# A change to a kernel

A Trainium2 kernel in raw Bass. Each change is traced through the code before it is run; then its result is given, and at the end why.

## The inputs

The reference program's inputs, by name, type and shape:

~~~text
x: float32 [16, 512, 512]
ctx_768: float32 [16, 512, 384]
L0_xattn_W_text: float32 [512, 512]
L0_xattn_b_text: float32 [512]
L0_xattn_W_audio: float32 [384, 512]
L0_xattn_b_audio: float32 [512]
L0_xattn_W_out: float32 [512, 512]
L0_xattn_b_out: float32 [512]
L0_xattn_g1: float32 [512]
L0_xattn_beta1: float32 [512]
L0_xattn_g2: float32 [512]
L0_xattn_beta2: float32 [512]
L0_xattn_g_out: float32 [512]
L0_xattn_beta_out: float32 [512]
~~~

## The kernel

This version passes the check below. Parts that the changes do not touch are left out, as marked.

~~~python
import concourse.bass as bass
from concourse import mybir
from contextlib import ExitStack
def cross_attention(nc, x_rows, x_cols, ctx_rows, ctx_cols, w_text, b_text, b_text_col, w_audio, w_audio_t, b_audio, b_audio_col,
                    w_out, b_out, g1, beta1, g2, beta2, g_out, beta_out, out):
    f32 = mybir.dt.float32
    f32r = mybir.dt.float32r
    ALU = mybir.AluOpType
    ACT = mybir.ActivationFunctionType
    AX = mybir.AxisListType
    P = 128
    BATCHES, _, ROWS_H = x_rows.shape
    H = w_out.shape[1]
    D = w_audio.shape[0]
    T = ROWS_H // H
    L = T * P
    KH = H // P
    KD = D // P
    assert T == 4 and KH == 4 and L == 512
    SCALE = float(H) ** -0.5
    EPS = 1e-5
    DMA = 16
    def done(b, per_batch, i):
        return b * per_batch + (i + 1)
    ctx = ExitStack()
    with ctx:
        def sb(name, shape, dt=f32):
            return ctx.enter_context(nc.sbuf_tensor(name, shape, dt))
        def sem(name):
            return ctx.enter_context(nc.semaphore(name))
        wt_hi, wt_lo = sb("wt_hi", [P, KH, H], f32r), sb("wt_lo", [P, KH, H], f32r)
        wa_hi, wa_lo = sb("wa_hi", [P, KD, H], f32r), sb("wa_lo", [P, KD, H], f32r)
# ... lines 33 to 36 left out
        G1, BETA1, G2, BETA2, BA, BT = range(6)
        bias_cols = sb("bias_cols", [P, 2, KH])
        ident = sb("ident", [P, P])
        ones = sb("ones", [P, P], f32r)
        consts = sb("consts", [P, 4, T])
        MINUS_HALF, EPSILON, ZERO, ONE = range(4)
        w_mean = sb("w_mean", [P, KD + KH + 2])
        xT_in, cT_in = sb("xT_in", [P, KH, L]), sb("cT_in", [P, KD, L])
        c_in = sb("c_in", [P, T, D])
        y = sb("y", [P, T, H])
        xT_hi, xT_lo = sb("xT_hi", [P, KH, L], f32r), sb("xT_lo", [P, KH, L], f32r)
        cT_hi, cT_lo = sb("cT_hi", [P, KD, L], f32r), sb("cT_lo", [P, KD, L], f32r)
        c_hi, c_lo = sb("c_hi", [P, T, D], f32r), sb("c_lo", [P, T, D], f32r)
        q_raw, k_raw = sb("q_raw", [P, KH, L]), sb("k_raw", [P, KH, L])
        work = sb("work", [P, T, L])
        squares = sb("squares", [P, KH, L])
        total_hi, total_lo = sb("total_hi", [P, L], f32r), sb("total_lo", [P, L], f32r)
        q_rstd, k_rstd = sb("q_rstd", [P, L]), sb("k_rstd", [P, L])
        qT_hi, qT_lo = sb("qT_hi", [P, KH, L], f32r), sb("qT_lo", [P, KH, L], f32r)
        kT_hi, kT_lo = sb("kT_hi", [P, KH, L], f32r), sb("kT_lo", [P, KH, L], f32r)
        pT_hi, pT_lo = sb("pT_hi", [P, T, L], f32r), sb("pT_lo", [P, T, L], f32r)
# ... lines 58 to 63 left out
        bank = [ctx.enter_context(nc.psum_tensor(f"bank{i}", [P, 512], f32)) for i in range(8)]
        A, B = bank[0:4], bank[4:8]
# ... lines 66 to 77 left out
        s_const = sem("constants_made")
# ... lines 79 to 89 left out
        s_chi, s_clo = sem("c_hi_made"), sem("c_lo_made")
        s_xres = sem("x_plus_res")
        class Side:
            def __init__(self, name, inT, in_hi, in_lo, w_hi, w_lo, chunks, raw, rstd, hi, lo, bias, g, beta):
                self.inT, self.in_hi, self.in_lo, self.w_hi, self.w_lo = inT, in_hi, in_lo, w_hi, w_lo
                self.chunks, self.raw, self.rstd, self.hi, self.lo = chunks, raw, rstd, hi, lo
                self.bias, self.g, self.beta = bias, g, beta
                self.product_made = sem(name + "_product")
                self.biased = sem(name + "_biased")
                self.squared = sem(name + "_squared")
                self.added = sem(name + "_squares_added")
                self.total_hi, self.total_lo = sem(name + "_total_hi"), sem(name + "_total_lo")
                self.summed = sem(name + "_summed")
                self.var_made = sem(name + "_var")
                self.rstd_made = sem(name + "_rstd")
                self.normed = sem(name + "_normed")
                self.affine = sem(name + "_affine")
                self.hi_made, self.lo_made = sem(name + "_hi"), sem(name + "_lo")
        audio = Side("audio", cT_in, cT_hi, cT_lo, wa_hi, wa_lo, KD, k_raw, k_rstd, kT_hi, kT_lo, 0, G2, BETA2)
        text = Side("text", xT_in, xT_hi, xT_lo, wt_hi, wt_lo, KH, q_raw, q_rstd, qT_hi, qT_lo, 1, G1, BETA1)
        s_smm, s_smax, s_sbias, s_exp = (
            sem("scores_product"), sem("scores_max"), sem("scores_bias"), sem("exp_made"))
        s_pinv = sem("p_inv_made")
        s_ptr, s_phi, s_plo = sem("pT_in_psum"), sem("pT_hi_made"), sem("pT_lo_made")
        s_pcmm, s_pchi, s_pclo = sem("p_ctx_product"), sem("pcT_hi_made"), sem("pcT_lo_made")
# ... lines 115 to 121 left out
        def _(sp):
            def load_xT(b):
                sp.dma_start(xT_in[:, :, :], x_cols[b, :, :]
                             .rearrange("p (c l) -> p c l", c=KH)).then_inc(s_xTin, DMA)
            def load_cT(b):
                sp.dma_start(cT_in[:, :, :], ctx_cols[b, :, :]
                             .rearrange("p (c l) -> p c l", c=KD)).then_inc(s_cTin, DMA)
            def load_c(b):
                sp.dma_start(c_in[:, :, :], ctx_rows[b, :, :]
                             .rearrange("p (t d) -> p t d", t=T)).then_inc(s_cin, DMA)
            def load_x(b):
                sp.dma_start(y[:, :, :], x_rows[b, :, :]
                             .rearrange("p (t h) -> p t h", t=T)).then_inc(s_xin, DMA)
            for inp, src, w, w_src, landed, w_landed, chunks in (
                    (cT_in, ctx_cols, wa_in, w_audio, s_cT0, s_wa, KD),
                    (xT_in, x_cols, wt_in, w_text, s_xT0, s_wt, KH)):
                for c in range(chunks):
                    sp.dma_start(w[:, c, :], w_src[c * P:(c + 1) * P, :]).then_inc(w_landed[c], DMA)
                    sp.dma_start(inp[:, c, :], src[0, :, c * L:(c + 1) * L]).then_inc(landed[c], DMA)
            sp.wait_ge(s_cTlo, KD)
            load_cT(1)
            sp.wait_ge(s_xTlo, KH)
            load_xT(1)
            sp.wait_ge(s_wvmm, KD)
            load_c(0)
            sp.wait_ge(s_resmm, 1)
            load_x(0)
            def step(b, next1=True, next2=True):
                if next2:
                    sp.wait_ge(s_xTlo, done(b + 1, KH, KH - 1))
                    load_xT(b + 2)
                    sp.wait_ge(s_cTlo, done(b + 1, KD, KD - 1))
                    load_cT(b + 2)
                if next1:
                    sp.wait_ge(s_clo, done(b, 1, 0))
                    load_c(b + 1)
                if not next1:
                    for t in range(T):
                        sp.wait_ge(s_yout, done(b, T, t))
                        sp.dma_start(out[b, :, t * H:(t + 1) * H], y[:, t, :]).then_inc(s_stored, DMA)
                    return
                sp.wait_ge(s_yout, done(b, T, T - 1))
                sp.dma_start(out[b, :, :].rearrange("p (t h) -> p t h", t=T), y[:, :, :]).then_inc(s_stored, DMA)
                sp.wait_ge(s_stored, DMA * (b + 1))
                load_x(b + 1)
            step(0)
            with sp.Fori(1, BATCHES - 2) as b:
                step(b)
            step(BATCHES - 2, next2=False)
            step(BATCHES - 1, next1=False, next2=False)
            sp.wait_ge(s_stored, DMA * (BATCHES - 1 + T))
        @block.tensor
        def _(pe):
            def product(psum, pairs, chunks, before_chunk=lambda k: None):
                for k in range(chunks):
                    before_chunk(k)
                    for n, (l, r) in enumerate(pairs):
                        last = nc.tensor.matmul(psum, l(k), r(k), start=(k == 0 and n == 0),
                                                stop=(k == chunks - 1 and n == len(pairs) - 1))
                return last
            def halves(t, left_hi, left_lo, right_hi, right_lo):
                rows = slice(t * P, (t + 1) * P)
                lh, ll = (lambda k: left_hi[:, k, rows]), (lambda k: left_lo[:, k, rows])
                rh, rl = (lambda k: right_hi[:, k, :]), (lambda k: right_lo[:, k, :])
                return [(lh, rh), (lh, rl), (ll, rh)]
            def tile_product(t, left_hi, left_lo, right_hi, right_lo, chunks, psum, before_chunk=lambda k: None):
                return product(psum, halves(t, left_hi, left_lo, right_hi, right_lo), chunks, before_chunk)
            def project_as_cut(side, banks, in_hi_made, in_lo_made, w_hi_made, w_lo_made):
                for k in range(side.chunks):
                    for n in range(3):
# ... lines 192 to 197 left out
                        for c in range(KH):
                            l, r = halves(c, side.w_hi, side.w_lo, side.in_hi, side.in_lo)[n]
                            last = nc.tensor.matmul(banks[c][:, :], l(k), r(k), start=(k == 0 and n == 0),
                                                    stop=(k == side.chunks - 1 and n == 2))
                            if k == side.chunks - 1 and n == 2:
                                last.then_inc(side.product_made, 1)
            def project(side, c):
                tile_product(c, side.w_hi, side.w_lo, side.in_hi, side.in_lo, side.chunks,
                             B[c][:, :]).then_inc(side.product_made, 1)
            def project_audio(b, reused=True):
                pe.wait_ge(s_cTlo, done(b, KD, KD - 1))
                for c in range(KH):
                    if reused:
                        pe.wait_ge(s_y, done(b - 2, T, c))
                    elif c == 0:
                        pe.wait_ge(s_wvlo, KD)
                    elif c == 3:
                        pe.wait_ge(s_res, 1)
                    project(audio, c)
            def project_text(b, chunks):
                pe.wait_ge(s_xTlo, done(b, KH, KH - 1))
                for c in chunks:
                    pe.wait_ge(audio.biased, done(b, KH, c))
                    project(text, c)
            def sum_partitions(side, b, psum):
                pe.wait_ge(side.total_lo, done(b, 1, 0))
                nc.tensor.matmul(psum, ones[:, :], total_hi[:, :], start=True, stop=False)
                nc.tensor.matmul(psum, ones[:, :], total_lo[:, :], start=False, stop=True).then_inc(side.summed, 1)
            def scores(b):
                pe.wait_ge(text.lo_made, done(b, KH, 0))
                def chunk(k):
                    pe.wait_ge(audio.lo_made, done(b, KH, k))
                    if k:
                        pe.wait_ge(text.lo_made, done(b, KH, k))
                for t in range(T):
                    tile_product(t, qT_hi, qT_lo, kT_hi, kT_lo, KH, A[t][:, :],
                                 chunk if t == 0 else lambda k: None).then_inc(s_smm, 1)
            def probs_t(b):
                pe.wait_ge(s_exp, done(b, T, T - 1))
                for j in range(T):
                    for t in range(T):
                        last = nc.tensor.transpose(A[j][:, t * P:(t + 1) * P], work[:, t, j * P:(j + 1) * P],
                                                   ident[:, :])
                    last.then_inc(s_ptr, 1)
            def probs_ctx(b, chunks):
                pe.wait_ge(s_clo, done(b, 1, 0))
                pe.wait_ge(s_plo, done(b, T, T - 1))
                for i in chunks:
                    d = slice(i * P, (i + 1) * P)
                    ch, cl = (lambda j: c_hi[:, j, d]), (lambda j: c_lo[:, j, d])
                    ph, pl = (lambda j: pT_hi[:, j, :]), (lambda j: pT_lo[:, j, :])
                    product(A[i][:, :], [(ch, ph), (cl, ph), (ch, pl)], T).then_inc(s_pcmm, 1)
            def output(b, next1):
                def chunk(k):
                    pe.wait_ge(s_pclo, done(b, KD, k))
                for t in range(T):
                    if next1:
                        pe.wait_ge(text.biased, done(b + 1, KH, t))
                    else:
                        pe.wait_ge(s_y, done(b - 1, T, t))
                    tile_product(t, pcT_hi, pcT_lo, wv_hi, wv_lo, KD, B[t][:, :],
                                 chunk if t == 0 else lambda k: None).then_inc(s_omm, 1)
            project_as_cut(audio, B, s_cThi, s_cTlo, s_wahi, s_walo)
            project_as_cut(text, A, s_xThi, s_xTlo, s_wthi, s_wtlo)
            pe.wait_ge(s_waT, DMA)
            pe.wait_ge(s_wo, DMA)
            for i in range(KD):
                pe.wait_ge(audio.biased, i + 1)
                for k in range(KH):
                    last = nc.tensor.matmul(B[i][:, :], waT_in[:, k, i * P:(i + 1) * P], wo_in[:, k, :],
                                            start=(k == 0), stop=(k == KH - 1))
                last.then_inc(s_wvmm, 1)
                if i == 1:
                    pe.wait_ge(s_ones, 1)
                    sum_partitions(audio, 0, B[3][:, :])
            sum_partitions(text, 0, A[3][:, :])
            pe.wait_ge(audio.var_made, 1)
            pe.wait_ge(s_bacols, 1)
            for k in range(KH):
                last = nc.tensor.matmul(B[3][:, :], ba_cols[:, k, 0:P], wo_in[:, k, :],
                                        start=(k == 0), stop=(k == KH - 1))
            last.then_inc(s_resmm, 1)
            pe.wait_ge(s_const, 5)
            def step(b, first=False, next1=True):
                scores(b)
                if next1:
                    project_audio(b + 1, reused=not first)
                probs_t(b)
                if next1:
                    project_text(b + 1, (0, 1))
                    pe.wait_ge(s_plo, done(b, T, T - 1))
                    sum_partitions(audio, b + 1, A[3][:, :])
                    project_text(b + 1, (2, 3))
                probs_ctx(b, (0, 1))
                if next1:
                    pe.wait_ge(audio.var_made, done(b + 1, 1, 0))
                    sum_partitions(text, b + 1, A[3][:, :])
                probs_ctx(b, (2,))
                output(b, next1)
            step(0, first=True)
            with pe.Fori(1, BATCHES - 1) as b:
                step(b)
            step(BATCHES - 1, next1=False)
        @block.scalar
        def _(act):
            def cut_xT(b, chunks):
                if 0 in chunks:
                    act.wait_ge(s_xTin, DMA * b)
                for c in chunks:
                    nc.scalar.activation(xT_hi[:, c, :], xT_in[:, c, :], ACT.Copy).then_inc(s_xThi, 1)
            def cut_cT(b):
                act.wait_ge(s_cTin, DMA * b)
                for c in range(KD):
                    nc.scalar.activation(cT_hi[:, c, :], cT_in[:, c, :], ACT.Copy).then_inc(s_cThi, 1)
            def first_hi(side, w, w_hi, w_col, landed, hi_made, w_hi_made):
                for c in range(side.chunks):
                    act.wait_ge(landed[c], DMA)
                    nc.scalar.activation(side.in_hi[:, c, :], side.inT[:, c, :], ACT.Copy).then_inc(hi_made, 1)
                    act.wait_ge(s_wmean, 2 * (w_col + c) + 2)
                    nc.scalar.activation(w_hi[:, c, :], w[:, c, :], ACT.Identity,
                                         bias=w_mean[:, w_col + c:w_col + c + 1]).then_inc(w_hi_made, 1)
            def cut_c(b):
                act.wait_ge(s_cin, DMA * (b + 1))
                nc.scalar.activation(c_hi[:, :, :], c_in[:, :, :], ACT.Copy).then_inc(s_chi, 1)
            def square(side, b, chunks):
                if side is text and 0 in chunks:
                    act.wait_ge(audio.total_lo, done(b, 1, 0))
                for c in chunks:
                    act.wait_ge(side.biased, done(b, KH, c))
                    nc.scalar.activation(squares[:, c, :], side.raw[:, c, :], ACT.Square).then_inc(side.squared, 1)
            def cut_total(side, b):
                act.wait_ge(side.added, done(b, 3, 2))
                nc.scalar.activation(total_hi[:, :], squares[:, 0, :], ACT.Copy).then_inc(side.total_hi, 1)
            def variance(side, b, psum):
                act.wait_ge(side.summed, done(b, 1, 0))
                nc.scalar.activation(side.rstd[:, :], psum[:, :], ACT.Identity, scale=1.0 / H,
                                     bias=consts[:, EPSILON, 0:1]).then_inc(side.var_made, 1)
            def affine(side, b, chunks=range(KH + 1)):
                for c in chunks:
                    if c < KH:
                        act.wait_ge(side.normed, done(b, KH, c))
                        nc.scalar.activation(side.raw[:, c, :], side.raw[:, c, :], ACT.Identity,
                                             scale=cols[:, side.g, c:c + 1],
                                             bias=cols[:, side.beta, c:c + 1]).then_inc(side.affine, 1)
                    if c:
                        act.wait_ge(side.affine, done(b, KH, c - 1))
                        nc.scalar.activation(side.hi[:, c - 1, :], side.raw[:, c - 1, :],
                                             ACT.Copy).then_inc(side.hi_made, 1)
            def exps(b, tiles):
                for t in tiles:
                    act.wait_ge(s_sbias, done(b, T, t))
                    nc.scalar.activation(work[:, t, :], A[t][:, :], ACT.Exp, scale=SCALE,
                                         bias=s_bias[:, t:t + 1],
                                         accum_out=p_sum[:, t:t + 1]).then_inc(s_exp, 1)
            def probs_hi(b):
                for j in range(T):
                    act.wait_ge(s_ptr, done(b, T, j))
                    nc.scalar.activation(pT_hi[:, j, :], A[j][:, :], ACT.Copy).then_inc(s_phi, 1)
            def probs_ctx_hi(b, i):
                act.wait_ge(s_pcmm, done(b, KD, i))
                nc.scalar.activation(pcT_hi[:, i, :], A[i][:, :], ACT.Copy).then_inc(s_pchi, 1)
            def norm_y(b, by_tile=False):
                for t in range(T):
                    if by_tile or t == 0:
                        act.wait_ge(s_ybias, done(b, 1, t))
                    nc.scalar.activation(y[:, t, :], y[:, t, :], ACT.Identity, scale=y_rstd[:, t:t + 1],
                                         bias=y_bias[:, t:t + 1]).then_inc(s_yn, 1)
            first_hi(audio, wa_in, wa_hi, 0, s_cT0, s_cThi, s_wahi)
            first_hi(text, wt_in, wt_hi, KD, s_xT0, s_xThi, s_wthi)
            square(audio, 0, range(KH))
            cut_total(audio, 0)
            square(text, 0, range(KH))
            act.wait_ge(s_const, 4)
            variance(audio, 0, B[3])
            cut_total(text, 0)
            affine(audio, 0)
            variance(text, 0, A[3])
            for i in range(KD):
                act.wait_ge(s_wvmm, i + 1)
                nc.scalar.activation(wv_hi[:, i, :], B[i][:, :], ACT.Copy).then_inc(s_wvhi, 1)
            affine(text, 0)
            cut_xT(1, range(KH))
            def step(b, first=False, next1=True, next2=True):
                if next1:
                    if not first:
                        act.wait_ge(s_omm, done(b - 1, T, T - 1))
                    cut_cT(b + 1)
                exps(b, (0,))
                if not first:
                    norm_y(b - 1)
                exps(b, (1,))
                cut_c(b)
                exps(b, (2, 3))
                if next1:
                    square(audio, b + 1, range(KH))
                probs_hi(b)
                if next1:
                    cut_total(audio, b + 1)
                    square(text, b + 1, (0, 1))
                    variance(audio, b + 1, A[3])
                    square(text, b + 1, (2,))
                    affine(audio, b + 1, (0, 1, 2))
                    square(text, b + 1, (3,))
                    affine(audio, b + 1, (3, 4))
                probs_ctx_hi(b, 0)
                if next2:
                    cut_xT(b + 2, (0, 1))
                if next1:
                    cut_total(text, b + 1)
                probs_ctx_hi(b, 1)
                if next2:
                    cut_xT(b + 2, (2, 3))
                if next1:
                    variance(text, b + 1, A[3])
                probs_ctx_hi(b, 2)
                if next1:
                    affine(text, b + 1)
            step(0, first=True)
            with act.Fori(1, BATCHES - 2) as b:
                step(b)
# ... lines 418 to 421 left out
        def _(dve):
            def f(ap):
                return ap.bitcast(f32)
            def row_mean(row, col, landed, landed_at):
                dve.wait_ge(landed, landed_at)
                nc.vector.reduce_sum(w_mean[:, col:col + 1], row, AX.X).then_inc(s_wmean, 1)
                dve.wait_ge(s_wmean, 2 * col + 1)
                nc.vector.tensor_scalar(w_mean[:, col:col + 1], w_mean[:, col:col + 1], -1.0 / H, None,
                                        ALU.mult).then_inc(s_wmean, 1)
# ... lines 431 to 447 left out
            def cut_xT(b, chunks):
                for c in chunks:
                    dve.wait_ge(s_xThi, done(b, KH, c))
                    nc.vector.tensor_tensor(xT_lo[:, c, :], xT_in[:, c, :], f(xT_hi[:, c, :]),
                                            ALU.subtract).then_inc(s_xTlo, 1)
            def cut_cT(b):
                for c in range(KD):
                    dve.wait_ge(s_cThi, done(b, KD, c))
                    nc.vector.tensor_tensor(cT_lo[:, c, :], cT_in[:, c, :], f(cT_hi[:, c, :]),
                                            ALU.subtract).then_inc(s_cTlo, 1)
            def cut_c(b):
                dve.wait_ge(s_chi, done(b, 1, 0))
                nc.vector.tensor_tensor(c_lo[:, :, :], c_in[:, :, :], f(c_hi[:, :, :]),
                                        ALU.subtract).then_inc(s_clo, 1)
            def add_bias(side, b, chunks, banks=B):
                for c in chunks:
                    dve.wait_ge(side.product_made, done(b, KH, c))
                    nc.vector.tensor_scalar(side.raw[:, c, :], banks[c][:, :],
                                            bias_cols[:, side.bias, c:c + 1], None,
                                            ALU.add).then_inc(side.biased, 1)
            def cut_total(side, b):
                dve.wait_ge(side.total_hi, done(b, 1, 0))
                nc.vector.tensor_tensor(total_lo[:, :], squares[:, 0, :], f(total_hi[:, :]),
                                        ALU.subtract).then_inc(side.total_lo, 1)
            def norm(side, b, c):
                if c == 0:
                    dve.wait_ge(side.rstd_made, done(b, 1, 0))
                nc.vector.tensor_tensor(side.raw[:, c, :], side.raw[:, c, :], side.rstd[:, :],
                                        ALU.mult).then_inc(side.normed, 1)
            def cut(side, b, c):
                dve.wait_ge(side.hi_made, done(b, KH, c))
                nc.vector.tensor_tensor(side.lo[:, c, :], side.raw[:, c, :], f(side.hi[:, c, :]),
                                        ALU.subtract).then_inc(side.lo_made, 1)
            def score_max(b, t):
                dve.wait_ge(s_smm, done(b, T, t))
                nc.vector.reduce_max(s_max[:, t:t + 1], A[t][:, :], AX.X).then_inc(s_smax, 1)
                dve.wait_ge(s_smax, done(b, T, t))
                nc.vector.tensor_scalar(s_bias[:, t:t + 1], s_max[:, t:t + 1], -SCALE, None,
                                        ALU.mult).then_inc(s_sbias, 1)
            def inverse_sums(b):
                dve.wait_ge(s_exp, done(b, T, T - 1))
                nc.vector.reciprocal(p_inv[:, :], p_sum[:, :]).then_inc(s_pinv, 1)
            def probs_lo(b):
                for j in range(T):
                    dve.wait_ge(s_phi, done(b, T, j))
                    nc.vector.tensor_tensor(pT_lo[:, j, :], A[j][:, :], f(pT_hi[:, j, :]),
                                            ALU.subtract).then_inc(s_plo, 1)
            def probs_ctx_lo(b, i):
                dve.wait_ge(s_pchi, done(b, KD, i))
                nc.vector.tensor_tensor(pcT_lo[:, i, :], A[i][:, :], f(pcT_hi[:, i, :]),
                                        ALU.subtract).then_inc(s_pclo, 1)
# ... lines 499 to 503 left out
            def output_rows(b, t):
                if t == 0:
                    dve.wait_ge(s_pinv, done(b, 1, 0))
                dve.wait_ge(s_xres, done(b, T, t))
                dve.wait_ge(s_omm, done(b, T, t))
                nc.vector.scalar_tensor_tensor(out=y[:, t, :], in0=B[t][:, :], scalar=p_inv[:, t:t + 1],
                                               in1=y[:, t, :], op0=ALU.mult, op1=ALU.add).then_inc(s_y, 1)
                dve.wait_ge(s_y, done(b, T, t))
                nc.vector.bn_stats(y_bn[:, t, :], y[:, t, :]).then_inc(s_ybn, 1)
                dve.wait_ge(s_walo, 1)
                dve.wait_ge(s_ybn, done(b, T, t))
                nc.vector.bn_aggr(y_mv[:, t, :], y_bn[:, t, :]).then_inc(s_ymv, 1)
            first_lo(audio, wa_in, 0, s_wa, s_cThi, s_cTlo, s_wahi, s_walo)
            first_lo(text, wt_in, KD, s_wt, s_xThi, s_xTlo, s_wthi, s_wtlo)
# ... lines 518 to 524 left out
            add_bias(text, 0, range(KH), A)
            dve.wait_ge(s_const, 4)
            nc.vector.tensor_copy(ones[:, :], consts[:, ONE, 0:1].broadcast_to([P, P])).then_inc(s_ones, 1)
            cut_total(audio, 0)
            nc.vector.tensor_copy(ba_cols, cols[:, BA, :].rearrange("p (c o) -> p c o", o=1)
                                  .broadcast_to([P, KH, P])).then_inc(s_bacols, 1)
            for c in range(KH):
                norm(audio, 0, c)
            cut_total(text, 0)
            for c in range(KH):
                cut(audio, 0, c)
            for c in range(KH):
# ... lines 537 to 539 left out
            for i in range(KD):
                dve.wait_ge(s_wvhi, i + 1)
                nc.vector.tensor_tensor(wv_lo[:, i, :], B[i][:, :], f(wv_hi[:, i, :]),
                                        ALU.subtract).then_inc(s_wvlo, 1)
            dve.wait_ge(s_rows, 3 * DMA)
            dve.wait_ge(s_resmm, 1)
            nc.vector.tensor_tensor(res_row[:, :], B[3][:, :], res_row[:, :], ALU.add).then_inc(s_res, 1)
            cut_xT(1, range(KH))
            def step(b, next1=True, next2=True):
                score_max(b, 0)
                if next1:
                    cut_cT(b + 1)
                score_max(b, 1)
                cut_c(b)
                score_max(b, 2)
                score_max(b, 3)
                inverse_sums(b)
                if next1:
                    add_bias(audio, b + 1, range(KH))
                probs_lo(b)
                if next1:
                    cut_total(audio, b + 1)
                    add_bias(text, b + 1, (0, 1, 2))
                    norm(audio, b + 1, 0)
                    norm(audio, b + 1, 1)
                    norm(audio, b + 1, 2)
                    add_bias(text, b + 1, (3,))
                    norm(audio, b + 1, 3)
                    for c in range(KH):
                        cut(audio, b + 1, c)
                probs_ctx_lo(b, 0)
                if next2:
                    cut_xT(b + 2, (0, 1))
                if next1:
                    cut_total(text, b + 1)
                probs_ctx_lo(b, 1)
                if next2:
                    cut_xT(b + 2, (2, 3))
                probs_ctx_lo(b, 2)
                if next1:
                    norm(text, b + 1, 0)
                    norm(text, b + 1, 1)
                    output_rows(b, 0)
                    norm(text, b + 1, 2)
                    cut(text, b + 1, 0)
                    norm(text, b + 1, 3)
                    output_rows(b, 1)
                    cut(text, b + 1, 1)
                    output_rows(b, 2)
                    cut(text, b + 1, 2)
                    cut(text, b + 1, 3)
                    output_rows(b, 3)
                else:
                    output_rows(b, 0)
                    for t in range(1, T):
                        output_rows(b, t)
                        scale_and_shift(b, t - 1)
                    scale_and_shift(b, T - 1)
# ... lines 598 to 603 left out
        def _(pool):
# ... lines 605 to 616 left out
            nc.gpsimd.affine_select(out=ident[:, :], in_=ident[:, :], compare_op=ALU.not_equal, fill=1.0,
                                    base=0, pattern=[[-1, P]], channel_multiplier=1).then_inc(s_const, 1)
            def add_squares(side, b, steps=(0, 1, 2)):
                for n in steps:
                    to, other = ((0, 1), (2, 3), (0, 2))[n]
                    if n < 2:
                        pool.wait_ge(side.squared, done(b, KH, other))
                    else:
                        pool.wait_ge(side.added, done(b, 3, 1))
                    nc.gpsimd.tensor_tensor(squares[:, to, :], squares[:, to, :], squares[:, other, :],
                                            ALU.add).then_inc(side.added, 1)
            def inverse_deviation(side, b):
                pool.wait_ge(side.var_made, done(b, 1, 0))
                nc.gpsimd.tensor_tensor(side.rstd[:, :], side.rstd[:, :],
                                        consts[:, MINUS_HALF, 0:1].broadcast_to([P, L]),
                                        ALU.pow).then_inc(side.rstd_made, 1)
            def add_residual(b, tiles):
                pool.wait_ge(s_xin, DMA * (b + 1))
                for t in tiles:
                    nc.gpsimd.tensor_tensor(y[:, t, :], y[:, t, :], res_row[:, :], ALU.add).then_inc(s_xres, 1)
            def norms(b, n, t):
                nc.gpsimd.tensor_tensor(y_var[:, t], y_mv[:, t, 1], consts[:, EPSILON, t], ALU.add).then_inc(s_yvar, 1)
                pool.wait_ge(s_yvar, done(b, 1, n))
                nc.gpsimd.tensor_tensor(y_rstd[:, t], y_var[:, t], consts[:, MINUS_HALF, t],
                                        ALU.pow).then_inc(s_yrs, 1)
                pool.wait_ge(s_yrs, done(b, 1, n))
                nc.gpsimd.tensor_tensor(y_mr[:, t], y_mv[:, t, 0], y_rstd[:, t], ALU.mult).then_inc(s_ymr, 1)
                pool.wait_ge(s_ymr, done(b, 1, n))
                nc.gpsimd.tensor_tensor(y_bias[:, t], consts[:, ZERO, t], y_mr[:, t],
                                        ALU.subtract).then_inc(s_ybias, 1)
            def finish(b):
                pool.wait_ge(s_ymv, done(b, T, T - 1))
                norms(b, 0, slice(0, T))
                for t in range(T):
                    pool.wait_ge(s_yn, done(b, T, t))
                    nc.gpsimd.tensor_tensor(y[:, t, :], y[:, t, :], go_row[:, :], ALU.mult).then_inc(s_yg, 1)
                    pool.wait_ge(s_yg, done(b, T, t))
                    nc.gpsimd.tensor_tensor(y[:, t, :], y[:, t, :], be_row[:, :], ALU.add).then_inc(s_yout, 1)
            def finish_last(b):
                for t in range(T):
                    pool.wait_ge(s_ymv, done(b, T, t))
                    norms(b, t, slice(t, t + 1))
            pool.wait_ge(s_const, 5)
            add_squares(audio, 0)
            add_squares(text, 0)
            inverse_deviation(audio, 0)
            inverse_deviation(text, 0)
            pool.wait_ge(s_res, 1)
            def step(b, first=False, next1=True):
                if not first:
                    finish(b - 1)
                if next1:
                    add_squares(audio, b + 1)
                add_residual(b, (0, 1))
                if next1:
                    inverse_deviation(audio, b + 1)
                    add_squares(text, b + 1, (0,))
                add_residual(b, (2, 3))
                if next1:
                    add_squares(text, b + 1, (1, 2))
                    inverse_deviation(text, b + 1)
# ... lines 678 to 682 left out
def kernel(**inputs):
# ... lines 684 to 687 left out
    P = 128
    x = _np.asarray(inputs["x"])
    c = _np.asarray(inputs["ctx_768"])
    def rows(a):
        n, r, d = a.shape
        return a.reshape(n, P, (r // P) * d)
    def columns(a):
        n, r, d = a.shape
        return a.reshape(n, P, r // P, d // P, P).transpose(0, 4, 3, 2, 1).reshape(n, P, (d // P) * r)
    def column(v):
        return v.reshape(-1, P).T
# ... lines 699 to 709 left out
    for name, a in given.items():
        a = _np.ascontiguousarray(a)
        arrays[f"in_{name}"] = a
        aps[name] = nc.dram_tensor(f"in_{name}", a.shape, _mybir.dt.from_np(a.dtype), kind="ExternalInput").ap()
    n, r, d = x.shape
    aps["out"] = nc.dram_tensor("out_rows", (n, P, (r // P) * d), _mybir.dt.float32, kind="ExternalOutput").ap()
# ... lines 716 to 719 left out
~~~

## The check

Each version is built for the chip and then run in the instruction-level simulator with its race detector on. The run must end, and the outputs must be finite and agree with the reference within bounds. A version can fail by a data race, a semaphore race, a deadlock, NaN or inf, wrong values, a read of memory that it has not written, or a refusal by the build. The simulator fills memory that was never written with NaN and refuses most reads of bytes that still belong to an earlier tile.

## Change 1, to the kernel above

~~~diff
--- before.py
+++ after.py
@@ -50,8 +50,7 @@
         q_raw, k_raw = sb("q_raw", [P, KH, L]), sb("k_raw", [P, KH, L])
         work = sb("work", [P, T, L])
         squares = sb("squares", [P, KH, L])
-        total_hi, total_lo = sb("total_hi", [P, L], f32r), sb("total_lo", [P, L], f32r)
-        q_rstd, k_rstd = sb("q_rstd", [P, L]), sb("k_rstd", [P, L])
+        diag_hi, diag_lo = sb("diag_hi", [P, T, P], f32r), sb("diag_lo", [P, T, P], f32r)
         qT_hi, qT_lo = sb("qT_hi", [P, KH, L], f32r), sb("qT_lo", [P, KH, L], f32r)
         kT_hi, kT_lo = sb("kT_hi", [P, KH, L], f32r), sb("kT_lo", [P, KH, L], f32r)
         pT_hi, pT_lo = sb("pT_hi", [P, T, L], f32r), sb("pT_lo", [P, T, L], f32r)
@@ -90,23 +89,27 @@
         s_chi, s_clo = sem("c_hi_made"), sem("c_lo_made")
         s_xres = sem("x_plus_res")
         class Side:
-            def __init__(self, name, inT, in_hi, in_lo, w_hi, w_lo, chunks, raw, rstd, hi, lo, bias, g, beta):
+            def __init__(self, name, inT, in_hi, in_lo, w_hi, w_lo, chunks, raw, hi, lo, bias, g, beta):
                 self.inT, self.in_hi, self.in_lo, self.w_hi, self.w_lo = inT, in_hi, in_lo, w_hi, w_lo
-                self.chunks, self.raw, self.rstd, self.hi, self.lo = chunks, raw, rstd, hi, lo
+                self.chunks, self.raw, self.hi, self.lo = chunks, raw, hi, lo
+                self.var, self.rstd = sb(name + "_var_eps", [P, T]), sb(name + "_rstd", [P, T])
+                self.rstd_hi, self.rstd_lo = sb(name + "_rstd_hi", [P, T], f32r), sb(name + "_rstd_lo", [P, T])
                 self.bias, self.g, self.beta = bias, g, beta
                 self.product_made = sem(name + "_product")
                 self.biased = sem(name + "_biased")
                 self.squared = sem(name + "_squared")
                 self.added = sem(name + "_squares_added")
-                self.total_hi, self.total_lo = sem(name + "_total_hi"), sem(name + "_total_lo")
                 self.summed = sem(name + "_summed")
-                self.var_made = sem(name + "_var")
-                self.rstd_made = sem(name + "_rstd")
+                self.var_made = sem(name + "_var_made")
+                self.rstd_made = sem(name + "_rstd_made")
+                self.rstd_hi_made, self.rstd_lo_made = sem(name + "_rstd_hi_made"), sem(name + "_rstd_lo_made")
+                self.diag_made = sem(name + "_diag_made")
+                self.spread = sem(name + "_rstd_spread")
                 self.normed = sem(name + "_normed")
                 self.affine = sem(name + "_affine")
                 self.hi_made, self.lo_made = sem(name + "_hi"), sem(name + "_lo")
-        audio = Side("audio", cT_in, cT_hi, cT_lo, wa_hi, wa_lo, KD, k_raw, k_rstd, kT_hi, kT_lo, 0, G2, BETA2)
-        text = Side("text", xT_in, xT_hi, xT_lo, wt_hi, wt_lo, KH, q_raw, q_rstd, qT_hi, qT_lo, 1, G1, BETA1)
+        audio = Side("audio", cT_in, cT_hi, cT_lo, wa_hi, wa_lo, KD, k_raw, kT_hi, kT_lo, 0, G2, BETA2)
+        text = Side("text", xT_in, xT_hi, xT_lo, wt_hi, wt_lo, KH, q_raw, qT_hi, qT_lo, 1, G1, BETA1)
         s_smm, s_smax, s_sbias, s_exp = (
             sem("scores_product"), sem("scores_max"), sem("scores_bias"), sem("exp_made"))
         s_pinv = sem("p_inv_made")
@@ -172,12 +175,14 @@
             sp.wait_ge(s_stored, DMA * (BATCHES - 1 + T))
         @block.tensor
         def _(pe):
-            def product(psum, pairs, chunks, before_chunk=lambda k: None):
+            def product(psum, pairs, chunks, before_chunk=lambda k: None, after_chunk=lambda k: None):
                 for k in range(chunks):
                     before_chunk(k)
                     for n, (l, r) in enumerate(pairs):
                         last = nc.tensor.matmul(psum, l(k), r(k), start=(k == 0 and n == 0),
                                                 stop=(k == chunks - 1 and n == len(pairs) - 1))
+                    if k < chunks - 1:
+                        after_chunk(k)
                 return last
             def halves(t, left_hi, left_lo, right_hi, right_lo):
                 rows = slice(t * P, (t + 1) * P)
@@ -201,9 +206,9 @@
                                                     stop=(k == side.chunks - 1 and n == 2))
                             if k == side.chunks - 1 and n == 2:
                                 last.then_inc(side.product_made, 1)
-            def project(side, c):
-                tile_product(c, side.w_hi, side.w_lo, side.in_hi, side.in_lo, side.chunks,
-                             B[c][:, :]).then_inc(side.product_made, 1)
+            def project(side, c, after_chunk=lambda k: None):
+                product(B[c][:, :], halves(c, side.w_hi, side.w_lo, side.in_hi, side.in_lo), side.chunks,
+                        after_chunk=after_chunk).then_inc(side.product_made, 1)
             def project_audio(b, reused=True):
                 pe.wait_ge(s_cTlo, done(b, KD, KD - 1))
                 for c in range(KH):
@@ -214,15 +219,23 @@
                     elif c == 3:
                         pe.wait_ge(s_res, 1)
                     project(audio, c)
-            def project_text(b, chunks):
+            def project_text(b, c, after_chunk=lambda k: None):
                 pe.wait_ge(s_xTlo, done(b, KH, KH - 1))
-                for c in chunks:
-                    pe.wait_ge(audio.biased, done(b, KH, c))
-                    project(text, c)
-            def sum_partitions(side, b, psum):
-                pe.wait_ge(side.total_lo, done(b, 1, 0))
-                nc.tensor.matmul(psum, ones[:, :], total_hi[:, :], start=True, stop=False)
-                nc.tensor.matmul(psum, ones[:, :], total_lo[:, :], start=False, stop=True).then_inc(side.summed, 1)
+                pe.wait_ge(audio.biased, done(b, KH, c))
+                project(text, c, after_chunk)
+            def sum_partitions(side, b, bank, t):
+                if t == 0:
+                    pe.wait_ge(side.added, done(b, 3, 2))
+                last = nc.tensor.matmul(bank[:, t:t + 1], squares[:, 0, t * P:(t + 1) * P], consts[:, ONE, 0:1],
+                                        start=True, stop=True)
+                if t == T - 1:
+                    last.then_inc(side.summed, 1)
+            def spread(side, b, bank):
+                pe.wait_ge(side.diag_made, done(b, 2, 1))
+                for diag in (diag_hi, diag_lo):
+                    last = nc.tensor.matmul(bank[:, :], ones[:, :], diag[:, :, :].rearrange("p t i -> p (t i)"),
+                                            start=(diag is diag_hi), stop=(diag is diag_lo))
+                last.then_inc(side.spread, 1)
             def scores(b):
                 pe.wait_ge(text.lo_made, done(b, KH, 0))
                 def chunk(k):
@@ -239,18 +252,17 @@
                         last = nc.tensor.transpose(A[j][:, t * P:(t + 1) * P], work[:, t, j * P:(j + 1) * P],
                                                    ident[:, :])
                     last.then_inc(s_ptr, 1)
-            def probs_ctx(b, chunks):
+            def probs_ctx(b, i, after_chunk=lambda k: None):
                 pe.wait_ge(s_clo, done(b, 1, 0))
                 pe.wait_ge(s_plo, done(b, T, T - 1))
-                for i in chunks:
-                    d = slice(i * P, (i + 1) * P)
-                    ch, cl = (lambda j: c_hi[:, j, d]), (lambda j: c_lo[:, j, d])
-                    ph, pl = (lambda j: pT_hi[:, j, :]), (lambda j: pT_lo[:, j, :])
-                    product(A[i][:, :], [(ch, ph), (cl, ph), (ch, pl)], T).then_inc(s_pcmm, 1)
-            def output(b, next1):
+                d = slice(i * P, (i + 1) * P)
+                ch, cl = (lambda j: c_hi[:, j, d]), (lambda j: c_lo[:, j, d])
+                ph, pl = (lambda j: pT_hi[:, j, :]), (lambda j: pT_lo[:, j, :])
+                product(A[i][:, :], [(ch, ph), (cl, ph), (ch, pl)], T, after_chunk=after_chunk).then_inc(s_pcmm, 1)
+            def output(b, tiles, next1=True):
                 def chunk(k):
                     pe.wait_ge(s_pclo, done(b, KD, k))
-                for t in range(T):
+                for t in tiles:
                     if next1:
                         pe.wait_ge(text.biased, done(b + 1, KH, t))
                     else:
@@ -267,11 +279,19 @@
                     last = nc.tensor.matmul(B[i][:, :], waT_in[:, k, i * P:(i + 1) * P], wo_in[:, k, :],
                                             start=(k == 0), stop=(k == KH - 1))
                 last.then_inc(s_wvmm, 1)
-                if i == 1:
+                if i == 0:
+                    pe.wait_ge(audio.biased, KH)
+                    pe.wait_ge(s_const, 4)
+                    for t in range(T):
+                        sum_partitions(audio, 0, B[3], t)
+                elif i == 1:
                     pe.wait_ge(s_ones, 1)
-                    sum_partitions(audio, 0, B[3][:, :])
-            sum_partitions(text, 0, A[3][:, :])
-            pe.wait_ge(audio.var_made, 1)
+                    pe.wait_ge(text.biased, KH)
+                    for t in range(T):
+                        sum_partitions(text, 0, A[3], t)
+                    spread(audio, 0, B[3])
+            spread(text, 0, A[3])
+            pe.wait_ge(audio.normed, KH)
             pe.wait_ge(s_bacols, 1)
             for k in range(KH):
                 last = nc.tensor.matmul(B[3][:, :], ba_cols[:, k, 0:P], wo_in[:, k, :],
@@ -283,17 +303,26 @@
                 if next1:
                     project_audio(b + 1, reused=not first)
                 probs_t(b)
-                if next1:
-                    project_text(b + 1, (0, 1))
-                    pe.wait_ge(s_plo, done(b, T, T - 1))
-                    sum_partitions(audio, b + 1, A[3][:, :])
-                    project_text(b + 1, (2, 3))
-                probs_ctx(b, (0, 1))
-                if next1:
-                    pe.wait_ge(audio.var_made, done(b + 1, 1, 0))
-                    sum_partitions(text, b + 1, A[3][:, :])
-                probs_ctx(b, (2,))
-                output(b, next1)
+                if not next1:
+                    for i in range(KD):
+                        probs_ctx(b, i)
+                    output(b, range(T), next1=False)
+                    return
+                project_text(b + 1, 0)
+                pe.wait_ge(s_plo, done(b, T, T - 1))
+                sum_partitions(audio, b + 1, A[3], 0)
+                project_text(b + 1, 1, lambda k: sum_partitions(audio, b + 1, A[3], k + 1))
+                project_text(b + 1, 2)
+                spread(audio, b + 1, A[3])
+                project_text(b + 1, 3)
+                probs_ctx(b, 0)
+                probs_ctx(b, 1)
+                pe.wait_ge(audio.normed, done(b + 1, KH, KH - 1))
+                sum_partitions(text, b + 1, A[3], 0)
+                probs_ctx(b, 2, lambda k: sum_partitions(text, b + 1, A[3], k + 1))
+                output(b, (0,))
+                spread(text, b + 1, A[3])
+                output(b, (1, 2, 3))
             step(0, first=True)
             with pe.Fori(1, BATCHES - 1) as b:
                 step(b)
@@ -321,17 +350,17 @@
                 nc.scalar.activation(c_hi[:, :, :], c_in[:, :, :], ACT.Copy).then_inc(s_chi, 1)
             def square(side, b, chunks):
                 if side is text and 0 in chunks:
-                    act.wait_ge(audio.total_lo, done(b, 1, 0))
+                    act.wait_ge(audio.summed, done(b, 1, 0))
                 for c in chunks:
                     act.wait_ge(side.biased, done(b, KH, c))
                     nc.scalar.activation(squares[:, c, :], side.raw[:, c, :], ACT.Square).then_inc(side.squared, 1)
-            def cut_total(side, b):
-                act.wait_ge(side.added, done(b, 3, 2))
-                nc.scalar.activation(total_hi[:, :], squares[:, 0, :], ACT.Copy).then_inc(side.total_hi, 1)
-            def variance(side, b, psum):
+            def variance(side, b, bank):
                 act.wait_ge(side.summed, done(b, 1, 0))
-                nc.scalar.activation(side.rstd[:, :], psum[:, :], ACT.Identity, scale=1.0 / H,
+                nc.scalar.activation(side.var[:, :], bank[:, 0:T], ACT.Identity, scale=1.0 / H,
                                      bias=consts[:, EPSILON, 0:1]).then_inc(side.var_made, 1)
+            def cut_rstd(side, b):
+                act.wait_ge(side.rstd_made, done(b, 1, 0))
+                nc.scalar.activation(side.rstd_hi[:, :], side.rstd[:, :], ACT.Copy).then_inc(side.rstd_hi_made, 1)
             def affine(side, b, chunks=range(KH + 1)):
                 for c in chunks:
                     if c < KH:
@@ -365,13 +394,13 @@
             first_hi(audio, wa_in, wa_hi, 0, s_cT0, s_cThi, s_wahi)
             first_hi(text, wt_in, wt_hi, KD, s_xT0, s_xThi, s_wthi)
             square(audio, 0, range(KH))
-            cut_total(audio, 0)
-            square(text, 0, range(KH))
             act.wait_ge(s_const, 4)
             variance(audio, 0, B[3])
-            cut_total(text, 0)
+            square(text, 0, range(KH))
+            cut_rstd(audio, 0)
+            variance(text, 0, A[3])
+            cut_rstd(text, 0)
             affine(audio, 0)
-            variance(text, 0, A[3])
             for i in range(KD):
                 act.wait_ge(s_wvmm, i + 1)
                 nc.scalar.activation(wv_hi[:, i, :], B[i][:, :], ACT.Copy).then_inc(s_wvhi, 1)
@@ -392,18 +421,16 @@
                     square(audio, b + 1, range(KH))
                 probs_hi(b)
                 if next1:
-                    cut_total(audio, b + 1)
-                    square(text, b + 1, (0, 1))
                     variance(audio, b + 1, A[3])
-                    square(text, b + 1, (2,))
+                    square(text, b + 1, (0,))
+                    cut_rstd(audio, b + 1)
+                    square(text, b + 1, (1, 2))
                     affine(audio, b + 1, (0, 1, 2))
                     square(text, b + 1, (3,))
                     affine(audio, b + 1, (3, 4))
                 probs_ctx_hi(b, 0)
                 if next2:
                     cut_xT(b + 2, (0, 1))
-                if next1:
-                    cut_total(text, b + 1)
                 probs_ctx_hi(b, 1)
                 if next2:
                     cut_xT(b + 2, (2, 3))
@@ -411,6 +438,7 @@
                     variance(text, b + 1, A[3])
                 probs_ctx_hi(b, 2)
                 if next1:
+                    cut_rstd(text, b + 1)
                     affine(text, b + 1)
             step(0, first=True)
             with act.Fori(1, BATCHES - 2) as b:
@@ -465,14 +493,17 @@
                     nc.vector.tensor_scalar(side.raw[:, c, :], banks[c][:, :],
                                             bias_cols[:, side.bias, c:c + 1], None,
                                             ALU.add).then_inc(side.biased, 1)
-            def cut_total(side, b):
-                dve.wait_ge(side.total_hi, done(b, 1, 0))
-                nc.vector.tensor_tensor(total_lo[:, :], squares[:, 0, :], f(total_hi[:, :]),
-                                        ALU.subtract).then_inc(side.total_lo, 1)
-            def norm(side, b, c):
+            def diagonals(side, b):
+                for diag, column, made in ((diag_hi, side.rstd, side.rstd_made), (diag_lo, side.rstd_lo, side.rstd_lo_made)):
+                    dve.wait_ge(made, done(b, 1, 0))
+                    nc.vector.tensor_tensor(diag[:, :, :],
+                                            ident[:, :].rearrange("p (o i) -> p o i", o=1).broadcast_to([P, T, P]),
+                                            column[:, :].rearrange("p (t o) -> p t o", o=1).broadcast_to([P, T, P]),
+                                            ALU.mult).then_inc(side.diag_made, 1)
+            def norm(side, b, c, bank=A[3]):
                 if c == 0:
-                    dve.wait_ge(side.rstd_made, done(b, 1, 0))
-                nc.vector.tensor_tensor(side.raw[:, c, :], side.raw[:, c, :], side.rstd[:, :],
+                    dve.wait_ge(side.spread, done(b, 1, 0))
+                nc.vector.tensor_tensor(side.raw[:, c, :], side.raw[:, c, :], bank[:, :],
                                         ALU.mult).then_inc(side.normed, 1)
             def cut(side, b, c):
                 dve.wait_ge(side.hi_made, done(b, KH, c))
@@ -525,12 +556,13 @@
             add_bias(text, 0, range(KH), A)
             dve.wait_ge(s_const, 4)
             nc.vector.tensor_copy(ones[:, :], consts[:, ONE, 0:1].broadcast_to([P, P])).then_inc(s_ones, 1)
-            cut_total(audio, 0)
             nc.vector.tensor_copy(ba_cols, cols[:, BA, :].rearrange("p (c o) -> p c o", o=1)
                                   .broadcast_to([P, KH, P])).then_inc(s_bacols, 1)
+            dve.wait_ge(s_const, 5)
+            diagonals(audio, 0)
             for c in range(KH):
-                norm(audio, 0, c)
-            cut_total(text, 0)
+                norm(audio, 0, c, B[3])
+            diagonals(text, 0)
             for c in range(KH):
                 cut(audio, 0, c)
             for c in range(KH):
@@ -558,8 +590,9 @@
                     add_bias(audio, b + 1, range(KH))
                 probs_lo(b)
                 if next1:
-                    cut_total(audio, b + 1)
-                    add_bias(text, b + 1, (0, 1, 2))
+                    add_bias(text, b + 1, (0, 1))
+                    diagonals(audio, b + 1)
+                    add_bias(text, b + 1, (2,))
                     norm(audio, b + 1, 0)
                     norm(audio, b + 1, 1)
                     norm(audio, b + 1, 2)
@@ -570,13 +603,12 @@
                 probs_ctx_lo(b, 0)
                 if next2:
                     cut_xT(b + 2, (0, 1))
-                if next1:
-                    cut_total(text, b + 1)
                 probs_ctx_lo(b, 1)
                 if next2:
                     cut_xT(b + 2, (2, 3))
                 probs_ctx_lo(b, 2)
                 if next1:
+                    diagonals(text, b + 1)
                     norm(text, b + 1, 0)
                     norm(text, b + 1, 1)
                     output_rows(b, 0)
@@ -627,9 +659,11 @@
                                             ALU.add).then_inc(side.added, 1)
             def inverse_deviation(side, b):
                 pool.wait_ge(side.var_made, done(b, 1, 0))
-                nc.gpsimd.tensor_tensor(side.rstd[:, :], side.rstd[:, :],
-                                        consts[:, MINUS_HALF, 0:1].broadcast_to([P, L]),
+                nc.gpsimd.tensor_tensor(side.rstd[:, :], side.var[:, :], consts[:, MINUS_HALF, :],
                                         ALU.pow).then_inc(side.rstd_made, 1)
+                pool.wait_ge(side.rstd_hi_made, done(b, 1, 0))
+                nc.gpsimd.tensor_tensor(side.rstd_lo[:, :], side.rstd[:, :], side.rstd_hi[:, :].bitcast(f32),
+                                        ALU.subtract).then_inc(side.rstd_lo_made, 1)
             def add_residual(b, tiles):
                 pool.wait_ge(s_xin, DMA * (b + 1))
                 for t in tiles:
@@ -658,8 +692,8 @@
                     norms(b, t, slice(t, t + 1))
             pool.wait_ge(s_const, 5)
             add_squares(audio, 0)
+            inverse_deviation(audio, 0)
             add_squares(text, 0)
-            inverse_deviation(audio, 0)
             inverse_deviation(text, 0)
             pool.wait_ge(s_res, 1)
             def step(b, first=False, next1=True):
@@ -667,9 +701,9 @@
                     finish(b - 1)
                 if next1:
                     add_squares(audio, b + 1)
+                    inverse_deviation(audio, b + 1)
                 add_residual(b, (0, 1))
                 if next1:
-                    inverse_deviation(audio, b + 1)
                     add_squares(text, b + 1, (0,))
                 add_residual(b, (2, 3))
                 if next1:
~~~

### Trace

**Step 1. The diff, in order.**
- Buffers: `total_hi/lo`, `q_rstd`, `k_rstd` go. `diag_hi/lo` [128,4,128] f32r come.
- `Side`: new `var`, `rstd`, `rstd_hi`, `rstd_lo` [128,4]; semaphores `rstd_hi_made`, `rstd_lo_made`, `diag_made`, `spread` replace the two totals.
- PE: `after_chunk` hook. `sum_partitions` now writes one column of a bank per call; new `spread`. `project_text`, `probs_ctx` and `output` are split; prologue and step are reordered around B[3] and A[3].
- ACT: `cut_total` goes, `variance` shrinks to [128,4], `cut_rstd` comes.
- DVE: `diagonals` comes, and `norm` reads a PSUM bank.
- Pool: `inverse_deviation` works on [128,4], adds a subtract, and moves earlier for audio.

**Step 2. Space and names.** Per partition, 8 KiB of totals and rstd go; 4 KiB of diagonals and 128 bytes of columns come, so space shrinks. Semaphores grow by four. New buffer names (`audio_rstd`, `audio_rstd_hi`) differ from semaphore names (`audio_rstd_made`, `audio_rstd_hi_made`). No printed line still uses a removed name.

**Step 3. Is the arithmetic right?** `squares[:, 0, t*P:(t+1)*P]` as stationary against `consts[:, ONE, 0:1]` gives out[i,t], the sum over partitions for token t*128+i. `var` adds EPS after 1/H, and `pow` with -0.5 gives rstd[i,t]. `diag[p,t,i]` is ident[p,i]*rstd[p,t]; ones-transposed times it puts rstd[i,t] in column t*128+i of every partition, the layout `raw[:, c, :]` needs. The low part is `rstd - rstd_hi`, rounded to f32r in `diag_lo`. The high diagonal is rounded from `rstd` at DVE's f32r write, and `rstd_hi` at ACT's. Values agree if both round alike; the Trainium skill does not say how f32r rounds, though both are ordinary writes into the same dtype.

**Step 4. Four `start=True` matmuls in one bank: does column 3 spoil columns 0 to 2?** The Trainium skill's PSUM page says `first_mm` clears written-bits of the whole bank but not data. Each column is a complete group (`start=True, stop=True`), and nothing accumulates later, so all four columns keep their sums. The groups left open around the hook are in B[1] and A[2], other banks. The hook fires for k=0,1,2, giving t=1,2,3; with t=0 issued before, all four columns are made. Both hosts have four chunks (KH, T). `summed` rises on t=3 only; matmuls complete in program order per the TensorE page, so it covers the others.

**Step 5. Operand rules.** `norm` has one PSUM input and one SBUF input: within the one-PSUM-input rule. Pool touches only SBUF. The fp32 matmul has both operands fp32; the `spread` operands are both f32r, N=512, one bank. The DVE broadcasts start at partition 0 on both inputs.

**Step 6. Prologue, b=0.** i=0: PE waits `audio.biased` 4, so DVE has finished reading B[3], and `s_const` 4 covers ONE (DVE uses the same value for ONE). The sums wait `audio.added` 3. ACT squares audio before `variance(audio)`, so that is reachable. `square(text)` waits `audio.summed` 1, so text cannot overwrite `squares` under PE's read. Pool then makes `rstd`, waits `rstd_hi_made` 1, which follows `square(text)` on ACT; that needs only `text.biased`, done by DVE before. Does Pool, holding `add_squares(text)` behind this, block it? `cut_rstd(audio)` needs no text total, so no cycle.
i=1: PE waits `text.biased` 4 (A[3] free), `text.added` 3, sums; then `spread(audio, 0, B[3])` waits `diag_made` 2. DVE waits `s_const` 5 before reading `ident`, then the two Pool results; nothing there needs PE beyond its audio sums at i=0 and what it issued before them. ACT's read of B[3] precedes `rstd_made` and hence `diag_made`, so the spread cannot collide with it.
Next, `norm(audio,0,c,B[3])`, then `diagonals(text,0)`; PE's i=2 uses B[2]. `spread(text,0,A[3])` follows, and the residual matmul on B[3] waits `audio.normed` 4. ACT has by then passed `variance(text)` and `cut_rstd(text)`, which depend on no affine.

**Step 7. Left-out lines.** The rest of the text loop after `cut(audio, 0, c)` is not printed; `norm`'s default bank A[3] fits the text spread there. Definitions of `ba_cols` and other views are hidden too, as is `first_lo`; the `ba_cols` write moves earlier past a removed wait, and no printed line shows an alias it would hit.

**Step 8. A middle trip, b=1, A[3].** `probs_t` fills A[3]; ACT and DVE read it; PE waits `s_plo` 8 before column 0. `audio.added` needs 9, from Pool after `finish(0)`. `variance(audio,2)` waits `summed` 3. Then ACT `square(text,2,(0,))` needs `text.biased` 9, from DVE's `add_bias(text,2,(0,1))`, which stands before `diagonals`. `cut_rstd` frees Pool's subtract, DVE's second diagonal lifts `diag_made` to 6, and PE, past `project_text(2,2)`, spreads. DVE's `add_bias(text,2,(2,))` needs only that projection. The loop closes without waiting on itself.
PE then waits `audio.normed` 12 before the text column 0, so DVE's reads of A[3] are over. Text's total needs square 3, behind affine 0..2, behind norms 0..2: all precede it.

**Step 9. Text half of the trip.** ACT `variance(text,2)` needs the hook's t=3 inside `probs_ctx(1,2)`, issued with no ACT dependency left. `probs_ctx_hi(1,2)`, then `cut_rstd(text)`; DVE does `probs_ctx_lo(1,2)` before `diagonals`. PE's `output(1,(0,))` needs `s_pclo` 6, already given by DVE before it blocks. Then the spread, then norms 0 and 1, and `output_rows(1,0)`. `scores(2)` reaches A[3] at t=3 after all `text.lo_made`, hence after all four norms.

**Step 10. Reuse of shared buffers.** Could `diagonals(text)` overwrite `diag_hi` while PE reads audio's? DVE has waited `audio.spread` in `norm` c=0; the next audio pass comes after `text.spread` likewise. `rstd` for b+1 is written by Pool after `var_made`, behind PE's sums, behind the earlier spread, behind both diagonals. `var` is rewritten after `cut_rstd` waited `rstd_made`. `squares` for the next audio is written after ACT waited `text.summed`. Pool's subtract reads its own `rstd`, but `rstd_hi_made` already proves that write complete, which also answers the GPSIMD page's warning about unordered Q7 cores.

**Step 11. Waits removed with the totals, and the last trip.** `cut_xT(b+2)` overwrites `xT_hi` after `s_pcmm` of chunk 0, which PE issues after `project_text(b+1, 3)`. At `next1=False`, PE takes three `probs_ctx` and `output(b, range(T), next1=False)`, with the old `s_y` wait. Pool's earlier `inverse_deviation(audio)` delays `add_residual(b)`, but nothing feeding it needs `s_xres` of b.

**Step 12. Weighing.** No fault was found. The riskiest access is the repeated reuse of A[3] for sums, spread and sums again; `pe.wait_ge(audio.normed, done(b + 1, KH, KH - 1))` and the `diag_made` wait close it. Remaining doubt lies in hidden views and the f32r rounding. The forecast is a pass.

Verdict before the run: it passes the check (chance of passing: 85 in 100).

### Result

The version passed the check.

## Why change 1 passed

A near version deadlocked:

~~~text
DeadlockException: Deadlock detected!
simulate(): machine quiescent with 43 timeline(s) still parked — deadlock:
  core 0 I-1206: parked on SemWait { wait: SyncWait { sync_type: semaphore, id: 161, ant_name: Some("text_biased"), wait_mode: sem_ge_imm, wait_value: Some(6), wait_reg: None }, receive_overhead_ns: 8 }
  core 0 I-1725: parked on SemWait { wait: SyncWait { sync_type: semaphore, id: 153, ant_name: Some("audio_rstd_lo_made"), wait_mode: sem_ge_imm, wait_value: Some(2), wait_reg: None }, receive_overhead_ns: 7 }
[cut]
~~~

From that version to this one:

~~~diff
--- before.py
+++ after.py
@@ -423,7 +423,7 @@
                 if next1:
                     variance(audio, b + 1, A[3])
-                    square(text, b + 1, (0, 1))
+                    square(text, b + 1, (0,))
                     cut_rstd(audio, b + 1)
-                    square(text, b + 1, (2,))
+                    square(text, b + 1, (1, 2))
                     affine(audio, b + 1, (0, 1, 2))
                     square(text, b + 1, (3,))
@@ -591,7 +591,7 @@
                 probs_lo(b)
                 if next1:
-                    add_bias(text, b + 1, (0,))
+                    add_bias(text, b + 1, (0, 1))
                     diagonals(audio, b + 1)
-                    add_bias(text, b + 1, (1, 2))
+                    add_bias(text, b + 1, (2,))
                     norm(audio, b + 1, 0)
                     norm(audio, b + 1, 1)
~~~

The easiest place to break is the circle between ACT and DVE around audio's rstd. DVE's `diagonals(audio, b + 1)` waits `rstd_lo_made`; Pool makes that only after `rstd_hi_made`, which comes from ACT's `cut_rstd(audio, b + 1)`. Each queue is in order, so whatever ACT needs from DVE before that cut must be issued by DVE before `diagonals`.

Here ACT runs only `square(text, b + 1, (0,))` first. At b=0 it waits `text_biased` 5, and DVE's `add_bias(text, b + 1, (0, 1))` raises it to 6 before blocking.

In the near version ACT squared `(0, 1)` first, so it waited for 6, while DVE added only `(0,)`, giving 5, and then blocked. The message shows both ends: one wait on `text_biased` for 6, one on `audio_rstd_lo_made` for 2. It does not print engines, but the code names them. Only DVE's second diagonal waits for `audio_rstd_lo_made`. ACT's square of chunk 1 waits for `text_biased` 6; PE's `output` also waits for 6 at t=1, but only after the audio spread, which needs that diagonal. Either changed hunk alone would break this circle (not run). The rule comes from the code's wait order, and the message confirms it.

Chunk 1 adds no new circle: PE issues `project_text(b + 1, 1, ...)` before `spread(audio, b + 1, A[3])`, and its hook adds no wait: column 0, issued before it, has already waited for `s_plo` and the audio total.

The trace in hindsight. The forecast was right. Step 8 decided it: it put `cut_rstd` behind only `square(text,2,(0,))`, with text.biased 9 coming from `add_bias(text,2,(0,1))` ahead of `diagonals`, and followed the way through Pool's subtract to the spread. That is the circle the near version closed.



Step 12 ranked the reuse of A[3] as riskiest; the near version broke in the queue order instead, which step 8 had closed. Step 7 rested on left-out lines, and step 3 left open how f32r rounds on the two engines. The pass settles both for the simulator's check: no race over the hidden views was reported and the values held. For the chip it settles neither.

To carry over. When a change adds a round trip between in-order queues, list for each blocking wait what its producer's queue must pass first, and check with numbers that the blocked queue has already issued its own share of that.
